# A change to a kernel

A Trainium2 kernel in raw Bass. Each change is traced through the code before it is run; then its result is given, and at the end why.

## The inputs

The reference program's inputs, by name, type and shape:

~~~text
x: float32 [8, 256, 512]
ctx_2048: float32 [8, 256, 512]
L0_attn_qkv_w: float32 [1536, 512]
L0_attn_qkv_b: float32 [1536]
L0_attn_gate_w: float32 [512, 512]
L0_attn_gate_b: float32 [512]
L0_attn_proj_w: float32 [512, 512]
L0_attn_proj_b: float32 [512]
L0_attn_norm_w: float32 [512]
L0_xattn_Wq: float32 [1024, 512]
L0_xattn_Wk: float32 [512, 128]
L0_xattn_Wv: float32 [512, 128]
L0_xattn_Wsk: float32 [512, 128]
L0_xattn_Wsv: float32 [512, 128]
L0_xattn_Wo: float32 [512, 512]
L0_ffn_base_w: float32 [512, 512]
L0_ffn_base_b: float32 [512]
L0_ffn_router_w: float32 [8, 512]
L0_ffn_router_b: float32 [8]
L0_ffn_lora_A: float32 [8, 512, 16]
L0_ffn_lora_B: float32 [8, 16, 512]
~~~

## The kernel

This version passes the check below. Parts that the changes do not touch are left out, as marked.

~~~python
from contextlib import ExitStack
import numpy as np
import concourse.bass as bass
from concourse import mybir
F32 = mybir.dt.float32
BF16 = mybir.dt.bfloat16
ALU = mybir.AluOpType
ACT = mybir.ActivationFunctionType
AX = mybir.AxisListType
P = 128
S = 32
NB, N, C = 8, 256, 512
T = N // P
KT = C // P
HA, DA = 16, 32
HT = P // DA
TOK = P // HA
GRP = P // TOK
# ... lines 19 to 25 left out
EARLY, LATE = 6, 4 + 2 + KVB + KT
BIG = -1.0e30
MAGIC = 12582912.0
EPS_RMS, EPS_LN = 1e-6, 1e-5
def constants():
    f = {}
# ... lines 32 to 58 stand in the diff
    b["rep"] = rep
    q, k = np.arange(S)[:, None], np.arange(S)[None, :]
    m = np.zeros((P, 2, 2, S))
    m[:S, 0] = np.where(k > q, 0.0, BIG)[:, None]
    m[:S, 1] = np.where(k <= q, 0.0, BIG)[:, None]
    b["mask_nat"] = m.reshape(P, -1)
    key = np.zeros((P, 2, 2, S))
    for r in range(2 * S):
        key[r, r // S, :, r % S] = 1
    b["key"] = key.reshape(P, -1)
    r = np.arange(2 * S)[:, None, None, None]
    qq = (np.arange(4)[:, None, None] * S + np.arange(S)[None, None, :])[None]
    ok = np.broadcast_to((qq - r >= 0) & (qq - r < WIN), (2 * S, 4, G, S))
    m = np.zeros((P, 4 * P))
    m[:2 * S] = np.where(ok, 0.0, BIG).reshape(2 * S, -1)
    b["mask_tr"] = m
    slope = (np.power(np.float32(2.0), (-8.0 * np.arange(HB, dtype=np.float32) / HB)) * np.float32(DB ** 0.5)).astype(np.float32)
    trunc = lambda v: (v.astype(np.float32).view(np.uint32) & 0xFFFF0000).view(np.float32)
    s1 = trunc(slope); s2 = trunc(slope - s1); s3 = slope - s1 - s2
    qx = np.zeros((HB, S)); qx[:, 3], qx[:, 4], qx[:, 5] = s1, s2, s3
    b["qx"] = np.broadcast_to(qx[None], (P, HB, S)).reshape(P, -1)
    kx = np.zeros((P, T, S)); kx[:, :, 0:3] = 1
    for t in range(T):
        kx[:, t, 3:6] = (np.arange(P) + P * t - N // 2)[:, None]
    b["kx"] = kx.reshape(P, -1)
    def pack(d):
# ... lines 85 to 87 left out
        return at, np.concatenate(list(d.values()), axis=1).astype(np.float32)
    return pack(f), pack(b)
def program(nc, d, out):
    (f_at, f_arr), (b_at, b_arr) = constants()
    ctx = ExitStack()
    with ctx:
        def sb(name, shape, dt=F32):
            return ctx.enter_context(nc.sbuf_tensor(name, shape, dt))
        class Signal:
            def __init__(self, name, per):
                self.sem = ctx.enter_context(nc.semaphore(name))
                self.per = per
            def upto(self, b, k=None):
                return self.per * b + (self.per if k is None else k)
            def __call__(self, eng, b, k=None):
                eng.wait_ge(self.sem, self.upto(b, k))
            def before(self, eng, b):
                if not (isinstance(b, int) and b == 0):
                    eng.wait_ge(self.sem, self.per * b)
        class Chain:
# ... lines 108 to 112 left out
            def link(self, ins):
                self.k += 1
                ins.then_inc(self.s.sem, 1)
                self.eng.wait_ge(self.s.sem, self.s.per * self.b + self.k)
            def end(self):
                assert self.k == self.s.per, (self.k, self.s.per)
        cf = sb("cf", [P, f_arr.shape[1]])
# ... lines 120 to 128 stand in the diff
        kx = bc("kx").rearrange("p (t c) -> p t c", t=T)
        qkv_sign = sb("qkv_sign", [P, KT, 3 * C], BF16)
        proj_sign = sb("proj_sign", [P, KT, C], BF16)
        base_t = sb("base_t", [P, KT, C])
        wq = sb("wq", [P, 2 * KT, C])
        wkv = sb("wkv", [P, 4, KT, P])
# ... lines 135 to 145 left out
        x_res = sb("x_res", [P, T, C])
        xq = sb("xq", [P, T, C], BF16)
        xq_t = sb("xq_t", [P, KT, N], BF16)
        st_a = sb("st_a", [P, 8, T])
        nat = sb("nat", [P, T, 3, C])
# ... lines 151 to 162 stand in the diff
        rinv_a = sb("rinv_a", [P, HA])
        out_a = sb("out_a", [P, T, C])
        q8 = out_a[:, :, :].rearrange("p t (n h) -> p t n h", h=HA)
        stats = sb("stats", [P, T, 6])
        mv_a = sb("mv_a", [P, T, 2])
# ... lines 168 to 201 left out
        ps = ctx.enter_context(nc.psum_tensor("ps", [P, 8, 512], F32))
        bank = lambda k: ps[:, k, :]
        bankb = lambda k: ps[:, k, :].bitcast(BF16)
# ... lines 205 to 227 left out
        xq_here = Signal("xq_here", 1)
        qkv_full = Signal("qkv_full", 6)
        nat_here = Signal("nat_here", 6)
        t8_here = Signal("t8_here", 6)
        vt_turn = Signal("vt_turn", 2)
# ... lines 233 to 239 stand in the diff
        s_max = Signal("s_max", 4)
        m_parts = Signal("m_parts", 2)
        m_turn = Signal("m_turn", 2)
        m_here = Signal("m_here", 2)
        st_full = Signal("st_full", 8)
        pa_here = Signal("pa_here", 8)
        oa_full = Signal("oa_full", 2)
        rec_full = Signal("rec_full", 1)
        outa_here = Signal("outa_here", 2)
# ... lines 249 to 313 left out
        def carried(eng, n):
            eng.sem_inc(carry[n], 1)
        ch = {n: Chain("ch_" + n, k) for n, k in dict(a1=2, a2=12, a3=4, a4=3, b1=4, b2=3, b3=2, b4=3, c1=15, c2=3).items()}
# ... lines 317 to 321 left out
        NEXT, A, B, C_ = -1, 0, 1, 2
# ... lines 323 to 336 left out
        def _(sp):
# ... lines 338 to 345 left out
            raw_load(1)
            sp.dma_start(cf[:, :], d["const_f"]).then_inc(const_in.sem, 16)
            early = [
                (qkv_bias[:, :], row(d["L0_attn_qkv_b"]).to_broadcast([P, 3 * C])),
                (proj_bias[:, :], row(d["L0_attn_proj_b"]).to_broadcast([P, C])),
# ... lines 351 to 357 stand in the diff
                if n == 1:
                    raw_load(2)
                sp.dma_start(dst, src).then_inc(w_in.sem, 16)
            raw_load(3)
            def late():
                raw_load(4)
                sp.dma_start(router_nat[:, :], d["L0_ffn_router_w"]).then_inc(rout_in.sem, 16)
                loads = [(wkv[:, n, :, :], d["L0_xattn_" + w].rearrange("(k p) n -> p k n", p=P))
                         for n, w in enumerate(("Wsk", "Wk", "Wsv", "Wv"))]
# ... lines 367 to 377 left out
            def a0(b):
                x_kept.before(sp, b)
                x_scaled.before(sp, b)
                a_max.before(sp, b)
                sp.dma_start(x_in[:, :, :], one(xv, b)).then_inc(x_here.sem, 16)
            def b1(b):
                ob_turn.before(sp, b)
                sp.dma_start(c_in[:, :, :], one(cv, b)).then_inc(c_here.sem, 16)
            def b2(b):
# ... lines 387 to 396 left out
            run(sp, [(NEXT, a0), (B, b2), (C_, c2), (A, b1)], late)
# ... lines 398 to 400 left out
        def _(pool):
# ... lines 402 to 408 left out
            def a0(b):
                a_max(pool, b)
                x_here(pool, b)
                x_round.before(pool, b)
                o_round.before(pool, b)
                carried(pool, "pool")
                for t in range(T):
                    ins = pool.tensor_scalar(y_a[:, t, :], x_in[:, t, :], st_a[:, 1, t:t + 1], 127.0, ALU.mult, ALU.mult)
                ins.then_inc(x_scaled.sem, 1)
            def a1(b):
                za_here.before(pool, b)
# ... lines 420 to 435 stand in the diff
                b_max(pool, b)
                x_round(pool, b)
                carried(pool, "pool")
                for t in range(T):
                    ins = pool.tensor_scalar(y_a[:, t, :], out_a[:, t, :], st_a[:, 5, t:t + 1], 127.0, ALU.mult, ALU.mult)
                ins.then_inc(o_scaled.sem, 1)
            def a4(b):
                va_here(pool, b)
                pool.tensor_tensor(rs_a[:, 3, :], rs_a[:, 2, :], neghalf, ALU.pow).then_inc(ra_here.sem, 1)
            def b4(b):
                vb_here(pool, b)
                pool.tensor_tensor(rs_b[:, 1, :], rs_b[:, 0, :], neghalf, ALU.pow).then_inc(rb_here.sem, 1)
            def c1(b):
                x2_turn(pool, b)
                for t in range(T):
                    ins = pool.tensor_tensor(z_c[:, t, :], x2[:, t, :], base_bias[:, :], ALU.add)
                ins.then_inc(x2_kept.sem, 1)
            def c2(b):
                vc_here(pool, b)
                pool.tensor_tensor(rs_c[:, 1, :], rs_c[:, 0, :], neghalf, ALU.pow).then_inc(rc_here.sem, 1)
            run(pool, [(A, a1), (C_, c1), (A, a3), (NEXT, a0), (C_, c2), (A, a4), (B, b4)])
        @block.scalar
        def _(act):
            act.dma_start(cb[:, 0:P], d["const_b"][:, 0:P]).then_inc(eye_in.sem, 16)
            act.dma_start(cb[:, P:], d["const_b"][:, P:]).then_inc(const_in.sem, 16)
# ... lines 461 to 465 left out
            for n in range(3):
                act.wait_ge(turned.sem, n + 1)
                act.activation(qkv_sign[:, :, n * C:(n + 1) * C].rearrange("p k (j o) -> p k j o", j=4),
                               ps[:, 2 * n:2 * n + 2, :].bitcast(BF16).rearrange("p b (k j o) -> p (b k) j o", k=2, j=4),
                               ACT.Copy).then_inc(kept.sem, 1)
            act.wait_ge(turned.sem, 4)
            act.activation(proj_sign[:, :, :].rearrange("p k (j o) -> p k j o", j=4),
                           ps[:, 6:8, :].bitcast(BF16).rearrange("p b (k j o) -> p (b k) j o", k=2, j=4),
                           ACT.Copy).then_inc(kept.sem, 1)
            def late():
                act.wait_ge(turned.sem, 5)
                act.activation(rl[:, :, 0:E], ps[:, 4, 0:KT * E].rearrange("p (k e) -> p k e", e=E), ACT.Copy).then_inc(kept.sem, 1)
                act.wait_ge(turned.sem, 6)
                act.activation(base_t[:, :, :], ps[:, 4:8, :], ACT.Copy).then_inc(kept.sem, 1)
            def a1(b):
                xq_turn(act, b)
                pr_full.before(act, b)
                act.activation(xq_t[:, :, :].rearrange("p k (t n) -> p t k n", t=T),
                               bankb(0).rearrange("p (t k n) -> p t k n", t=T, k=KT), ACT.Copy).then_inc(xq_here.sem, 1)
            def a1_q(b):
                qt_turn(act, b)
                act.activation(q_t[:, :, :], bank(1).rearrange("p (k n) -> p k n", k=KT), ACT.Copy).then_inc(qt_here.sem, 1)
            def a1_v(b):
                vt_turn(act, b)
                for t in range(T):
                    act.activation(v8t[t].rearrange("p (c a) d -> p a c d", a=HT),
# ... lines 492 to 504 stand in the diff
                act.activation(nat[:, t, 0, :], out_a[:, t, :], ACT.Square,
                               accum_out=st_a[:, 3, t:t + 1]).then_inc(sq_here.sem, 1)
            def a3_t(b):
                oq_turn(act, b)
                act.activation(xq_t[:, :, :].rearrange("p k (t n) -> p t k n", t=T),
                               bankb(0).rearrange("p (t k n) -> p t k n", t=T, k=KT), ACT.Copy).then_inc(oq_here.sem, 1)
            def b1_x1(b):
                for t in range(T):
                    x1_turn(act, b, t + 1)
                    act.activation(x1_t[:, :, t * P:(t + 1) * P], bank(6 + t).rearrange("p (k n) -> p k n", k=KT),
                                   ACT.Copy).then_inc(x1t_here.sem, 1)
            def b1_c(b):
                for t in range(T):
                    c_turn(act, b, t + 1)
                    act.activation(c_t[:, :, t * P:(t + 1) * P], bank(4 + t).rearrange("p (k n) -> p k n", k=KT),
                                   ACT.Copy).then_inc(ct_here.sem, 1)
            def b1_k(b, t):
# ... lines 522 to 524 left out
                else:
                    qb_turn.before(act, b)
                act.activation(kn[:, :, :, 0:DB], bank(4)[:, 0:2 * P].rearrange("p (s g d) -> p s g d", s=2, g=KVB),
                               ACT.Copy).then_inc(q_first.sem, 1)
            def b1_q(b, t):
# ... lines 530 to 532 left out
                act.activation(qn[:, :, 0:DB], bank(5).rearrange("p (h d) -> p h d", d=DB),
                               ACT.Copy).then_inc(q_first.sem, 1)
            def b1_keep(b, t):
                for n in range(4):
                    qb_turn(act, b, 6 * t + 2 + n + 1)
                    act.activation(qt_b[:, 4 * t:4 * t + 4, 2 * n:2 * n + 2, :].rearrange("p i g q -> p g i q"),
                                   bankb(6 + n % 2).rearrange("p (g i q) -> p g i q", g=2, i=4),
                                   ACT.Copy).then_inc(qb_act.sem, 1)
            def b2(b):
                mb_turn(act, b)
                act.activation(maxt_b[:, :, :], bankb(4)[0:3 * S, 0:2 * P].rearrange("p (a q) -> p a q", a=2),
                               ACT.Copy).then_inc(mb_here.sem, 1)
# ... lines 545 to 554 left out
            def b3_keep(b, r):
# ... lines 556 to 558 left out
                act.activation(o_tb[:, :, :], ps[:, 6:8, :].rearrange("p b (i n) -> p (b i) n", i=4),
                               ACT.Copy).then_inc(ob_here.sem, 1)
            def b4(b):
                of_turn(act, b)
                act.activation(o_fb[:, :, :].rearrange("p h (i q) -> p i h q", q=S),
                               ps[:, 6:8, :].rearrange("p b (i h q) -> p (b i) h q", h=G, q=S), ACT.Copy).then_inc(of_here.sem, 1)
            def c1_x2(b):
                for t in range(T):
                    x2_turn(act, b, t + 1)
                    act.activation(x2_t[:, :, t * P:(t + 1) * P], bank(6 + t).rearrange("p (k n) -> p k n", k=KT),
                                   ACT.Copy).then_inc(x2t_here.sem, 1)
# ... lines 570 to 572 left out
            def c2(b):
                gm_turn(act, b)
                act.activation(gm_t[:, :, :], bank(0)[:, 0:2 * P].rearrange("p (t n) -> p t n", t=T), ACT.Copy).then_inc(gmt_here.sem, 1)
            of = lambda f, n: lambda b: f(b, n)
            of = lambda f, *n: lambda b: f(b, *n)
            exps = lambda m: [(B, of(b3, m, 0)), (B, of(b3, m, 1))]
            run(act, [(B, b1_c), (C_, c1_x2), (B, b1_x1), (C_, c1), (A, a1_q), (B, of(b1_k, 0)), (B, of(b1_q, 0)),
                      (A, a1_v), (B, of(b1_k, 1)), (B, of(b1_keep, 0)), (B, of(b1_q, 1)), (B, of(b1_keep, 1)),
                      (A, of(a2_m, 0)), (A, of(a2_x, 0, range(4))), (A, of(a3_sq, 0)), (A, of(a2_m, 1)), (A, of(a2_x, 1, range(3))),
                      (B, b2), (A, of(a2_x, 1, [3]))] + exps(0) + [(A, of(a3_sq, 1)), (C_, c2)] + exps(1) + exps(2) + exps(3) + [(A, a3_t)]
                + [(B, of(b3, 4, 0)), (B, of(b3_keep, 0)), (B, of(b3, 4, 1))] + exps(5) + exps(6) + exps(7)
                + [(B, of(b3_keep, 1)), (NEXT, a1), (B, b4)], late)
        @block.tensor
        def _(pe):
            pe.wait_ge(eye_in.sem, 16)
            for n in range(4):
                pe.wait_ge(signed.sem, n + 1)
                for k in range(KT):
                    for j in range(4):
                        mm = pe.transpose(bankb(2 * n + k // 2)[:, (k % 2) * C + j * P:(k % 2) * C + (j + 1) * P],
                                          sgn[n % 2][:, j, k * P:(k + 1) * P], eyeb)
# ... lines 594 to 597 left out
            pe.matmul(bank(3)[:, 0:4], ones, abs_sums[:, :], start=True, stop=True).then_inc(total.sem, 1)
# ... lines 599 to 602 left out
            def late():
                pe.wait_ge(rout_in.sem, 16)
                for k in range(KT):
                    mm = pe.transpose(bank(4)[:, k * E:(k + 1) * E], router_nat[0:E, k * P:(k + 1) * P], eye[0:E, 0:E])
# ... lines 607 to 609 left out
                for k in range(KT):
                    for j in range(4):
                        mm = pe.transpose(bank(4 + k)[:, j * P:(j + 1) * P], raw[0][:, j, k * P:(k + 1) * P], eye)
# ... lines 613 to 615 left out
            def a1(b):
# ... lines 617 to 619 left out
                for t in range(T):
                    for k in range(KT):
                        mm = pe.transpose(bankb(0)[:, t * C + k * P:t * C + (k + 1) * P], xq[:, t, k * P:(k + 1) * P], eyeb)
                mm.then_inc(xq_turn.sem, 1)
            def a1_qkv(b, t, which=range(3)):
                if t == 0 and 0 in which:
                    xq_here(pe, b)
                    za_here.before(pe, b)
# ... lines 628 to 634 left out
            def a1_state(b):
                nat_here(pe, b, 4)
                for k in range(KT):
                    mm = pe.transpose(bank(1)[:, k * P:(k + 1) * P], nat[:, 1, 0, k * P:(k + 1) * P], eye)
# ... lines 639 to 644 left out
            def a1_v(b, t):
# ... lines 646 to 650 left out
                t8_here(pe, b, 3 * t + 3)
                carried(pe, "pe")
                for j in range(GRP):
                    c, a = j // HT, j % HT
                    mm = pe.transpose(bank(a)[:, (t * 4 + c) * DA:(t * 4 + c + 1) * DA],
                                      v8[a * S:(a + 1) * S, c * TOK:(c + 1) * TOK, :].rearrange("p n h -> p (n h)"),
# ... lines 657 to 691 stand in the diff
                        for a in range(HT):
                            mm = pe.matmul(bank(1)[a * S:(a + 1) * S, c * P:(c + 1) * P], ones[:, 0:S], p_a[:, c * HT + a, :],
                                           start=True, stop=True)
                    mm.then_inc(oa_full.sem, 1)
                    if t == 1:
                        for f in range(KT):
                            mm = pe.matmul(bank(2)[:, f * P:(f + 1) * P], q_t[:, f, :], kv_bd[:, f, :], start=True, stop=True)
                        mm.then_inc(rec_full.sem, 1)
            def a3_t(b):
                o_round(pe, b)
                for t in range(T):
                    for k in range(KT):
                        mm = pe.transpose(bankb(0)[:, t * C + k * P:t * C + (k + 1) * P], xq[:, t, k * P:(k + 1) * P], eyeb)
# ... lines 705 to 713 left out
            def b1_x1(b):
                x2t_here.before(pe, b)
                for t in range(T):
                    x1_here(pe, b, t + 1)
                    for k in range(KT):
                        mm = pe.transpose(bank(6 + t)[:, k * P:(k + 1) * P], x1[:, t, k * P:(k + 1) * P], eye)
                    mm.then_inc(x1_turn.sem, 1)
            def b1_c(b):
                c_here(pe, b)
                zb_here.before(pe, b)
                for t in range(T):
                    for k in range(KT):
                        mm = pe.transpose(bank(4 + t)[:, k * P:(k + 1) * P], c_in[:, t, k * P:(k + 1) * P], eye)
# ... lines 727 to 756 left out
            def b1_kt(b, t):
# ... lines 758 to 760 left out
                for half in range(2):
                    if t:
                        qb_act(pe, b, 3 + half)
                    for g in range(4):
                        for src in range(2):
                            o = bankb(6 + half)[:, g * C // 2:(g + 1) * C // 2].rearrange("p (c s k) -> p c s k", s=2, k=S)[:, :, src, :]
                            mm = pe.transpose(o, kn[:, src, 4 * half + g, :], eyeb)
                    mm.then_inc(qb_turn.sem, 1)
            def b1_qt(b, t, quarters):
                q_slots(pe, b, 2 * t + 2)
                for q in quarters:
# ... lines 772 to 775 left out
                    for g in range(2):
                        for hh in range(G):
                            o = bankb(6 + q % 2)[:, g * C:(g + 1) * C].rearrange("p (i h q) -> p i h q", i=4, h=G)[:, :, hh, :]
                            mm = pe.transpose(o, qn[:, (2 * q + g) * G + hh, :], eyeb)
                    mm.then_inc(qb_turn.sem, 1)
            def b2(b, i):
# ... lines 782 to 798 left out
            def b2_max(b):
                mb_parts(pe, b)
                for a in range(2):
                    mm = pe.transpose(bankb(4)[0:3 * S, a * P:(a + 1) * P], maxp_b[:, a, :, :, :].rearrange("p a i g -> p (a i g)"), eyeb)
                mm.then_inc(mb_turn.sem, 1)
            def b3_s(b, m, half):
# ... lines 805 to 828 left out
            def b3_back(b, r):
                ob_here(pe, b, r + 1)
                for i in range(QB):
                    k = 4 * r + i // 4 if r else 3 * (i // 4)
                    mm = pe.transpose(bank(k)[:, (i % 4) * P:(i % 4 + 1) * P], o_tb[:, i, :], eye)
                mm.then_inc(ob_turn.sem, 1)
            def b4_on(b):
                on_here(pe, b)
                for i in range(QB):
                    mm = pe.transpose(bank(6 + i // 4)[:, (i % 4) * P:(i % 4 + 1) * P], on_b[:, i, :, :].rearrange("p g d -> p (g d)"), eye)
# ... lines 839 to 844 left out
            def c1_x2(b):
                for t in range(T):
                    x2_here(pe, b, t + 1)
                    for k in range(KT):
                        mm = pe.transpose(bank(6 + t)[:, k * P:(k + 1) * P], x2[:, t, k * P:(k + 1) * P], eye)
# ... lines 850 to 856 left out
            def c2_gates(b):
                zc_here.before(pe, b)
                if isinstance(b, int) and b + 2 >= NB:
                    za_here(pe, NB - 1)
                else:
                    outa_here(pe, b + 2)
                gm_here(pe, b)
                for t in range(T):
                    mm = pe.transpose(bank(0)[:, t * P:(t + 1) * P], gm[:, t, :], eye)
# ... lines 866 to 873 left out
            of = lambda f, n: lambda b: f(b, n)
            of = lambda f, *n: lambda b: f(b, *n)
            def attend(m, *between):
                return [(B, of(b3_s, m, 0)), (B, of(b3_w, m - 1)), (B, of(b3_s, m, 1)), *between]
            run(pe, [(B, b1_c), (A, of(a1_qkv, 1)), (C_, c1_x2), (B, b1_x1), (C_, c1), (B, b1_v),
# ... lines 879 to 889 stand in the diff
                + attend(1, (C_, of(c2, 0, 0))) + attend(2, (C_, of(c2, 0, 1))) + attend(3, (A, a3_t), (C_, of(c2, 1, 0)))
                + attend(4, (C_, of(c2, 1, 1))) + attend(5, (A, of(a3, 0))) + attend(6, (A, of(a3, 1)), (B, of(b3_back, 0)))
                + attend(7)
                + [(B, of(b3_w, 7)), (NEXT, a1), (B, of(b3_back, 1)), (NEXT, of(a1_qkv, 0, [0])), (B, b4_on),
                   (NEXT, of(a1_qkv, 0, [1])), (B, of(b4, 0)), (B, of(b4, 1)), (NEXT, of(a1_qkv, 0, [2]))], late)
        @block.vector
        def _(dve):
            for n in range(4):
# ... lines 898 to 907 left out
            link0(dve.tensor_scalar(wscale[:, 0:1], wscale[:, 2:3], 1.0 / (3 * C * C), 1e-5, ALU.mult, ALU.max))
            link0(dve.tensor_scalar(wscale[:, 1:2], wscale[:, 3:4], 1.0 / (C * C), 1e-5, ALU.mult, ALU.max))
            link0(dve.tensor_scalar(wscale[:, 0:2], wscale[:, 0:2], 1.0 / 127.0, None, ALU.mult))
# ... lines 911 to 913 left out
            def a0(b):
# ... lines 915 to 918 left out
                c.link(dve.tensor_scalar(st_a[:, 0, :], st_a[:, 7, :], 1e-5, None, ALU.max))
                dve.reciprocal(st_a[:, 1, :], st_a[:, 0, :]).then_inc(a_max.sem, 1)
                c.link(dve.tensor_scalar(st_a[:, 2, :], st_a[:, 0, :], wscale[:, 0:1], None, ALU.mult))
                c.end()
            def a0_round(b):
                x_scaled(dve, b)
                oq_turn.before(dve, b)
                dve.tensor_scalar(xq[:, :, :], y_a[:, :, :], MAGIC, MAGIC, ALU.add, ALU.subtract).then_inc(x_round.sem, 1)
            def a1_nat(b, t, which=range(3)):
                for w in which:
                    qkv_full(dve, b, 3 * t + w + 1)
                    dve.scalar_tensor_tensor(nat[:, t, w, :], bank(1 + w), st_a[:, 2, t:t + 1], qkv_bias[:, w * C:(w + 1) * C],
                                             ALU.mult, ALU.add).then_inc(nat_here.sem, 1)
            def a1_t8(b, t, which):
                if t == 0:
                    x1_here.before(dve, b)
                for w in which:
                    dst = (q8[:, t, :, :], k8[:, t, :, :], v8[:, :, :])[w]
# ... lines 937 to 939 left out
                    dve.transpose(dst.rearrange("p n h -> p h n"), nat[:, t, w, :].rearrange("p (h d) -> p h d", d=DA)).then_inc(t8_here.sem, 1)
            def a1_state(b):
                kv_full(dve, b)
                for s in range(HT):
                    ins = dve.tensor_copy(kv_bd[s * S:(s + 1) * S, :, s * S:(s + 1) * S],
                                          bank(2)[s * S:(s + 1) * S, :].rearrange("p (k n) -> p k n", k=KT)[:, :, s * S:(s + 1) * S])
                ins.then_inc(kv_here.sem, 1)
            def a2_max(b, t):
# ... lines 948 to 965 stand in the diff
                    c.link(dve.transpose(out_a[:, t, :].rearrange("p (h d) -> p h d", d=DA), back(0)))
                    c.link(dve.reciprocal(rinv_a[:, :], sum_a[:, :, 0]))
                    ins = dve.tensor_tensor(out_a[:, t, :].rearrange("p (h d) -> p h d", d=DA),
                                            out_a[:, t, :].rearrange("p (h d) -> p h d", d=DA),
                                            rinv_a[:, :].unsqueeze(2).to_broadcast([P, HA, DA]), ALU.mult)
                    if t == 0:
                        ins.then_inc(outa_here.sem, 1)
                    else:
# ... lines 974 to 976 left out
                        dve.tensor_tensor(out_a[:, t, :], bank(2), out_a[:, t, :], ALU.add).then_inc(outa_here.sem, 1)
                        c.end()
            def a3(b):
                c = ch["a3"]; c.start(dve, b)
                sq_here(dve, b)
                dve.tensor_scalar(rs_a[:, 0, :], st_a[:, 3, :], 1.0 / C, EPS_RMS, ALU.mult, ALU.add).then_inc(ms_here.sem, 1)
                rms_here(dve, b)
                for t in range(T):
                    ins = dve.scalar_tensor_tensor(out_a[:, t, :], out_a[:, t, :], rs_a[:, 1, t:t + 1], norm_w[:, :], ALU.mult, ALU.mult)
                c.link(ins)
                c.link(dve.tensor_reduce(st_a[:, 7, :], out_a[:, :, :], AX.X, ALU.max, apply_absolute_value=True))
                c.link(dve.tensor_scalar(st_a[:, 4, :], st_a[:, 7, :], 1e-5, None, ALU.max))
                dve.reciprocal(st_a[:, 5, :], st_a[:, 4, :]).then_inc(b_max.sem, 1)
                c.link(dve.tensor_scalar(st_a[:, 6, :], st_a[:, 4, :], wscale[:, 1:2], None, ALU.mult))
# ... lines 991 to 993 left out
                dve.tensor_scalar(xq[:, :, :], y_a[:, :, :], MAGIC, MAGIC, ALU.add, ALU.subtract).then_inc(o_round.sem, 1)
            def a3_z(b):
                x_kept(dve, b)
                for t in range(T):
                    pr_full(dve, b, t + 1)
                    dve.scalar_tensor_tensor(out_a[:, t, :], bank(1 + t), st_a[:, 6, t:t + 1], x_res[:, t, :], ALU.mult, ALU.add).then_inc(za_here.sem, 1)
            def norm_stats(c, z, mv, rs, row, here):
                for t in range(T):
                    c.link(dve.bn_stats(stats[:, t, :], z[:, t, :]))
                carried(dve, "dve")
                for t in range(T):
                    ins = dve.bn_aggr(mv[:, t, :], stats[:, t, :])
                c.link(ins)
                dve.tensor_scalar(rs[:, row, :], mv[:, :, 1], EPS_LN, None, ALU.add).then_inc(here.sem, 1)
            def norm_apply(b, z, mv, rs, row, rstd, dst, done):
                rstd(dve, b)
                for t in range(T):
                    ins = dve.tensor_scalar(dst[:, t, :], z[:, t, :], mv[:, t, 0:1], rs[:, row + 1, t:t + 1], ALU.subtract, ALU.mult)
# ... lines 1012 to 1018 left out
            def a4(b):
                x2_here.before(dve, b)
# ... lines 1021 to 1024 left out
            def b1_k(b, t):
# ... lines 1026 to 1032 left out
                dve.tensor_tensor(kr, bank(4)[:, 0:2 * P].rearrange("p (h d) -> p h d", d=DB), k1[:, :, 0:DB], ALU.subtract).then_inc(q_read.sem, 1)
# ... lines 1034 to 1037 left out
                c.link(dve.tensor_copy(k1[:, :, DB:2 * DB], kr))
                dve.tensor_tensor(k1[:, :, 2 * DB:3 * DB], kr, k1[:, :, DB:2 * DB], ALU.subtract).then_inc(q_slots.sem, 1)
            def b1_q(b, t):
# ... lines 1041 to 1043 left out
                dve.tensor_tensor(qr, bank(5).rearrange("p (h d) -> p h d", d=DB), qn[:, :, 0:DB], ALU.subtract).then_inc(q_read.sem, 1)
# ... lines 1045 to 1049 left out
                c.link(dve.tensor_copy(qn[:, :, 3 * DB:4 * DB], qr))
                dve.tensor_tensor(qn[:, :, 5 * DB:6 * DB], qr, qn[:, :, 3 * DB:4 * DB], ALU.subtract).then_inc(q_slots.sem, 1)
                if t == T - 1:
                    c.end()
            def b1_keep(b, t):
                for n in range(2):
                    qb_turn(dve, b, 6 * t + n + 1)
                    dve.tensor_copy(kt_b[:, 4 * n:4 * n + 4, 4 * t:4 * t + 4, :],
                                    bankb(6 + n).rearrange("p (g c k) -> p g c k", g=4, c=4)).then_inc(kb_dve.sem, 1)
            def b2(b, i):
                cols = (min(i, 2) + 1) * 2 * S
                for half in range(2):
                    sb_full(dve, b, 2 * i + half + 1)
                    dve.tensor_reduce(max_b[:, 0, i, 4 * half:4 * half + 4],
                                      ps[:, 4 + 2 * half:6 + 2 * half, :].rearrange("p b (g n) -> p (b g) n", g=2)[:, :, 0:cols],
                                      AX.X, ALU.max).then_inc(sb_max.sem, 1)
            def b2_max(b):
                c = ch["b2"]; c.start(dve, b)
# ... lines 1068 to 1070 left out
                for a in range(2):
                    ins = dve.tensor_scalar(maxp_b[:, a, 0, :, :], m0[:, a], -1.0, None, ALU.mult)
                c.link(ins)
                for a in range(2):
                    ins = dve.scalar_tensor_tensor(m1[:, a], m0[:, a], -1.0, maxp_b[:, a, 0, :, :], ALU.mult, ALU.subtract)
                c.link(ins)
                for a in range(2):
                    ins = dve.tensor_copy(maxp_b[:, a, 1, :, :], m1[:, a])
                c.link(ins)
                for a in range(2):
                    ins = dve.tensor_tensor(maxp_b[:, a, 2, :, :], m1[:, a], maxp_b[:, a, 1, :, :], ALU.subtract)
                ins.then_inc(mb_parts.sem, 1)
                c.end()
            def b3(b, r):
# ... lines 1085 to 1093 left out
                c.link(ins)
                for n in range(2):
                    ins = dve.tensor_tensor(on_b[:, 4 * n:4 * n + 4, 4 * r:4 * r + 4, :], o[n][:, :, :, 0:DB],
                                            rinv_b[:, 4 * n:4 * n + 4, :].unsqueeze(3).to_broadcast([P, 4, 4, DB]), ALU.mult)
# ... lines 1098 to 1108 left out
            def b4_x2(b):
                y_sent.before(dve, b)
                norm_apply(b, x1, mv_b, rs_b, 0, rb_here, x2, x2_here)
            def c1(b):
# ... lines 1113 to 1116 left out
                rmp = ramp.unsqueeze(1).to_broadcast([P, T, E])
                pl = bank(0).rearrange("p (t n) -> p t n", t=T)
                c.link(dve.tensor_tensor(gr(0), pl[:, :, 0:E], router_bias[:, :].unsqueeze(1).to_broadcast([P, T, E]), ALU.add))
                c.link(dve.tensor_reduce(gs_c[:, 0, :], gr(0), AX.X, ALU.max))
                dve.tensor_tensor(gr(1), gr(0), wide(0), ALU.subtract).then_inc(lg_here.sem, 1)
                ex_here(dve, b)
                at = 2
                for n in range(2):
                    c.link(dve.tensor_reduce(gs_c[:, 1 + n, :], gr(at), AX.X, ALU.max))
                    c.link(dve.tensor_tensor(gr(3), gr(at), wide(1 + n), ALU.is_equal))
                    c.link(dve.tensor_tensor(gr(4), gr(3), rmp, ALU.mult))
                    c.link(dve.tensor_reduce(gs_c[:, 3, :], gr(4), AX.X, ALU.max))
                    c.link(dve.tensor_tensor(gr(6 + n), gr(4), wide(3), ALU.is_equal))
                    if n == 0:
                        c.link(dve.scalar_tensor_tensor(gr(5), gr(6), -2.0, gr(2), ALU.mult, ALU.add))
                        at = 5
                c.link(dve.tensor_tensor(gr(8), gr(6), gr(7), ALU.add))
                c.link(dve.tensor_tensor(gr(9), gr(8), gr(2), ALU.mult))
# ... lines 1135 to 1137 left out
                dve.scalar_tensor_tensor(gr(10), gr(9), SCALING, wide(5), ALU.mult, ALU.mult).then_inc(g1.sem, 1); g1(dve, b, 3)
                gm_turn.before(dve, b)
                for t in range(T):
                    ins = dve.tensor_tensor(gm[:, t, :].rearrange("p (e r) -> p e r", e=E), pl[:, t, E:E + P].rearrange("p (e r) -> p e r", e=E),
                                            g_c[:, 10, t, :].unsqueeze(2).to_broadcast([P, E, R]), ALU.mult)
# ... lines 1143 to 1150 left out
                zc_here(dve, b)
                norm_stats(c, z_c, mv_c, rs_c, 0, vc_here)
                c.end()
                norm_apply(b, z_c, mv_c, rs_c, 0, rc_here, z_c, y_here)
            of = lambda f, *n: lambda b: f(b, *n)
            of = lambda f, *n: lambda b: f(b, *n)
            run(dve, [(A, of(a1_t8, 0, (0, 1, 2))), (A, of(a1_nat, 1)), (A, of(a1_t8, 1, (0, 1))), (C_, c1),
                      (B, b1_v), (A, a1_state), (B, of(b1_k, 0)), (A, of(a1_t8, 1, (2,))), (B, of(b1_q, 0)), (B, of(b1_keep, 0)),
                      (B, of(b1_k, 1)), (B, of(b1_q, 1)), (B, of(b1_keep, 1)),
                      (A, of(a2_max, 0)), (B, of(b2, 0)), (B, of(b2, 1)), (B, of(b2, 2)), (B, of(b2, 3)), (A, of(a2_out, 0)),
                      (B, of(b2, 4)), (A, of(a2_max, 1)), (B, of(b2, 5)), (B, of(b2, 6)), (B, of(b2, 7)),
                      (B, b2_max), (A, of(a2_out, 1)), (A, a3), (NEXT, a0), (NEXT, a0_round), (C_, c2), (A, a3_z), (B, of(b3, 0)),
                      (A, a4_stats), (B, of(b3, 1)), (NEXT, of(a1_nat, 0, [0, 1])), (B, of(b4_z, 0)), (B, of(b4_z, 1)), (B, b4), (NEXT, of(a1_nat, 0, [2])), (B, b4_x2), (A, a4)])
_INS = ["x", "ctx_2048", "L0_attn_qkv_w", "L0_attn_qkv_b", "L0_attn_proj_w", "L0_attn_proj_b", "L0_attn_norm_w",
        "L0_xattn_Wq", "L0_xattn_Wk", "L0_xattn_Wv", "L0_xattn_Wsk", "L0_xattn_Wsv", "L0_xattn_Wo",
        "L0_ffn_base_w", "L0_ffn_base_b", "L0_ffn_router_w", "L0_ffn_router_b", "L0_ffn_lora_A", "L0_ffn_lora_B"]
def kernel(**inputs):
    import ml_dtypes
    import concourse.bacc as bacc
    from concourse.bass_utils import run_bass_kernel_spmd
    nc = bacc.Bacc("TRN2", target_bir_lowering=False, num_devices=1)
    (_, f_arr), (_, b_arr) = constants()
    arrays = {name: np.ascontiguousarray(inputs[name]) for name in _INS}
    arrays["const_f"] = f_arr
    arrays["const_b"] = b_arr.astype(ml_dtypes.bfloat16)
# ... lines 1176 to 1181 left out
~~~

## The check

Each version is built for the chip and then run in the instruction-level simulator with its race detector on. The run must end, and the outputs must be finite and agree with the reference within bounds. A version can fail by a data race, a semaphore race, a deadlock, NaN or inf, wrong values, a read of memory that it has not written, or a refusal by the build. The simulator fills memory that was never written with NaN and refuses most reads of bytes that still belong to an earlier tile. The race detector takes semaphore waits and drains, with what follows from them, as order. Queue order serves between TensorE's matmuls and transposes, except in the row-tile case below; on another engine it does not order a compute instruction's write after an earlier compute instruction's read, whatever the distance. It also counts as data races, when nothing orders them, two engines on one PSUM bank and 32-partition quadrant, reads included; two matmuls from different row tiles of one tiling mode into one bank and quadrant; and two Pool instructions in which different Q7 cores both read or both write the same 16 partitions, the cores being counted from each operand's start partition. A wait on an engine's compute instruction covers its earlier compute instructions. Most reads of SBUF or PSUM bytes last written under another tensor's name are refused, padding included.

## Change 1, to the kernel above

~~~diff
--- before.py
+++ after.py
@@ -32,27 +32,25 @@
     f["eye"] = np.eye(P)
     f["ones"] = np.ones((P, P))
     f["ramp"] = np.broadcast_to(np.arange(E, 0, -1.0), (P, E))
-    f["strip"] = np.repeat(np.eye(HT), S, axis=0)
     f["neghalf"] = np.full((P, 2), -0.5)
     b = {}
     b["eye"] = np.eye(P)
     tok = np.arange(P) // HA
-    sel = np.zeros((P, GRP, P))
-    for p in range(3):
-        for j in range(GRP):
-            sel[p * GRP + j, j, :] = 1
+    sel = np.zeros((HT, S, HT, P))
+    for c in range(HT):
+        sel[:, 3 * c:3 * c + 3, c, :] = 1
     for r in range(TOK):
-        sel[3 * GRP + r, :, :] = tok == r
+        sel[:, 3 * HT + r, :, :] = tok == r
     b["sel"] = sel.reshape(P, -1)
-    low = np.zeros((P, P))
+    low = np.zeros((P, HT, S))
     for r in range(TOK):
-        low[3 * GRP + r] = np.where(tok == r, 0.0, BIG)
-    b["maxt0"] = low
-    tokhot, other = np.zeros((P, P)), np.zeros((P, 4, P))
+        low[:, :, 3 * HT + r] = np.where(tok == r, 0.0, BIG)[:, None]
+    b["maxp0"] = low.reshape(P, -1)
+    tokhot, other = np.zeros((HT, S, P)), np.zeros((HT, S, 4, P))
     for r in range(TOK):
-        tokhot[r] = tok == r
-        other[r] = np.where(tok == r, 0.0, BIG)
-    b["tokhot"], b["other"] = tokhot, other.reshape(P, -1)
+        tokhot[:, r] = tok == r
+        other[:, r] = np.where(tok == r, 0.0, BIG)
+    b["tokhot"], b["other"] = tokhot.reshape(P, -1), other.reshape(P, -1)
     rep = np.zeros((P, P))
     for q in range(S):
         rep[q, q::S] = 1
@@ -120,9 +118,9 @@
         cb = sb("cb", [P, b_arr.shape[1]], BF16)
         fc = lambda n: cf[:, f_at[n][0]:f_at[n][0] + f_at[n][1]]
         bc = lambda n: cb[:, b_at[n][0]:b_at[n][0] + b_at[n][1]]
-        eye, ones, ramp, strip, neghalf = fc("eye"), fc("ones"), fc("ramp"), fc("strip"), fc("neghalf")
+        eye, ones, ramp, neghalf = fc("eye"), fc("ones"), fc("ramp"), fc("neghalf")
         eyeb, rep, key, mask_tr = bc("eye"), bc("rep"), bc("key"), bc("mask_tr")
-        sel = bc("sel").rearrange("p (h g) -> p h g", h=GRP)
+        sel = bc("sel").rearrange("p (c g) -> p c g", c=HT)
         tokhot, other = bc("tokhot"), bc("other")
         mask_nat = bc("mask_nat").rearrange("p (r k) -> p r k", r=2)
         qx = bc("qx").rearrange("p (h c) -> p h c", h=HB)
@@ -151,12 +149,12 @@
         y_a = nat[:, :, 1, :]
         q_t = sb("q_t", [P, KT, P])
         k8 = sb("k8", [P, T, S, HA])
-        q_bd = sb("q_bd", [P, 4, HT, P])
         v8t = [nat[:, t, t, :].rearrange("p (j d) -> p j d", j=GRP) for t in range(T)]
         kv_bd = sb("kv_bd", [P, KT, P])
         p_a = sb("p_a", [P, HA, P])
-        max_a = sb("max_a", [P, 3, HA])
-        maxp_a = sb("maxp_a", [P, 3, HA], BF16)
+        max_a = sb("max_a", [P, 2, HT, HT])
+        maxp_a = sb("maxp_a", [P, HT, S], BF16)
+        piece = [maxp_a[:, :, p:3 * HT:3] for p in range(3)]
         maxt_a = sb("maxt_a", [P, P], BF16)
         sum_a = sb("sum_a", [P, HA, DA])
         v8 = sum_a[:, :, :].rearrange("p a b -> p (a b)").rearrange("p (n h) -> p n h", h=HA)
@@ -233,7 +231,6 @@
         vt_here = Signal("vt_here", 2)
         qt_turn = Signal("qt_turn", 1)
         qt_here = Signal("qt_here", 1)
-        bd_here = Signal("bd_here", 2)
         kv_full = Signal("kv_full", 1)
         kv_here = Signal("kv_here", 1)
         s_full = Signal("s_full", 4)
@@ -351,7 +348,7 @@
                 (norm_w[:, :], row(d["L0_attn_norm_w"]).to_broadcast([P, C])),
                 (base_bias[:, :], row(d["L0_ffn_base_b"]).to_broadcast([P, C])),
                 (router_bias[:, :], row(d["L0_ffn_router_b"]).to_broadcast([P, E])),
-                (maxt_a[:, :], d["const_b"][:, b_at["maxt0"][0]:b_at["maxt0"][0] + P]),
+                (maxp_a[:, :, :], d["const_b"][:, b_at["maxp0"][0]:b_at["maxp0"][0] + P].rearrange("p (a s) -> p a s", a=HT)),
             ]
             assert len(early) == EARLY
             for n, (dst, src) in enumerate(early):
@@ -420,16 +417,6 @@
                 for t in range(T):
                     ins = pool.tensor_tensor(x_res[:, t, :], x_in[:, t, :], proj_bias[:, :], ALU.add)
                 ins.then_inc(x_kept.sem, 1)
-                for t in range(T):
-                    t8_here(pool, b, 3 * t + 1)
-                    if t:
-                        st_full(pool, b, 4)
-                    else:
-                        st_full.before(pool, b)
-                    carried(pool, "pool")
-                    for s in range(HT):
-                        ins = pool.tensor_scalar(q_bd[:, :, s, :], q8[:, t, :, :].rearrange("p (c n) h -> p c (n h)", c=4), strip[:, s:s + 1], 1.0, ALU.mult, ALU.mult)
-                    ins.then_inc(bd_here.sem, 1)
             def a3(b):
                 ms_here(pool, b)
                 pool.tensor_tensor(rs_a[:, 1, :], rs_a[:, 0, :], neghalf, ALU.pow).then_inc(rms_here.sem, 1)
@@ -492,13 +479,13 @@
                                    ps[:, 0:4, t * P:(t + 1) * P].rearrange("p a (c d) -> p a c d", c=4), ACT.Copy).then_inc(vt_here.sem, 1)
             def a2_m(b, t):
                 m_turn(act, b, t + 1)
-                act.activation(maxt_a[0:3 * GRP, :], bankb(3)[0:3 * GRP, 0:P], ACT.Copy).then_inc(m_here.sem, 1)
+                act.activation(maxt_a[:, :], bankb(3)[:, 0:P], ACT.Copy).then_inc(m_here.sem, 1)
             def a2_x(b, t, quarters):
                 for c in quarters:
                     st_full(act, b, 4 * t + c + 1)
                     if c == 0 and t == 1:
                         oa_full(act, b, 1)
-                    act.activation(p_a[:, c * HT:(c + 1) * HT, :], bank(c).rearrange("p (h n) -> p h n", h=HT),
+                    act.activation(p_a[:, c * HT:(c + 1) * HT, :], ps[:, 0:HT, c * P:(c + 1) * P],
                                    ACT.Exp, scale=DA ** -0.5).then_inc(pa_here.sem, 1)
             def a3_sq(b, t):
                 outa_here(act, b, t + 1)
@@ -657,35 +644,42 @@
                                       eye[a * S:(a + 1) * S, a * S:(a + 1) * S])
                 mm.then_inc(vt_turn.sem, 1)
             def a2_s(b, t, quarters):
-                    bd_here(pe, b, t + 1)
                     t8_here(pe, b)
-                    if t == 0:
-                        vt_here(pe, b)
+                    if 0 in quarters:
+                        if t == 0:
+                            vt_here(pe, b)
+                        else:
+                            outa_here(pe, b, 1)
+                        for a in range(HT):
+                            rows = slice(a * S, (a + 1) * S)
+                            pe.matmul(bank(a), tokhot[rows, :], other[rows, :], start=True, stop=False)
                     for c in quarters:
-                        if t and c == 0:
-                            outa_here(pe, b, 1)
-                        pe.matmul(bank(c), tokhot, other, start=True, stop=False)
+                        toks = slice(c * TOK, (c + 1) * TOK)
                         for a in range(HT):
-                            mm = pe.matmul(bank(c)[:, a * P:(a + 1) * P], q_bd[:, c, a, :],
-                                           k8[:, t, c * TOK:(c + 1) * TOK, :].rearrange("p n h -> p (n h)"),
-                                           start=False, stop=(a == HT - 1))
+                            rows = slice(a * S, (a + 1) * S)
+                            mm = pe.matmul(bank(a)[:, c * P:(c + 1) * P], q8[rows, t, toks, :].rearrange("p n h -> p (n h)"),
+                                           k8[rows, t, toks, :].rearrange("p n h -> p (n h)"), start=False, stop=(c == HT - 1))
                         if c % 2:
                             mm.then_inc(s_full.sem, 1)
             def a2_m(b, t):
                     m_parts(pe, b, t + 1)
                     carried(pe, "pe")
-                    pe.transpose(bankb(3)[0:3 * GRP, 0:P], maxp_a[:, :, :].rearrange("p a h -> p (a h)"), eyeb).then_inc(m_turn.sem, 1)
+                    pe.transpose(bankb(3)[:, 0:P], maxp_a[:, :, :].rearrange("p a s -> p (a s)"), eyeb).then_inc(m_turn.sem, 1)
             def a2_x(b, t, quarters):
                     m_here(pe, b, t + 1)
                     for c in quarters:
+                        toks = slice(c * TOK, (c + 1) * TOK)
                         for a in range(HT):
-                            pe.matmul(bank(c)[:, a * P:(a + 1) * P], sel[0:3 * GRP + TOK, c * HT + a, :], maxt_a[0:3 * GRP + TOK, :],
-                                      start=(a == 0), stop=False)
-                        pe.matmul(bank(c), k8[:, t, c * TOK:(c + 1) * TOK, :].rearrange("p n h -> p (n h)"),
-                                  q_bd[:, c, :, :].rearrange("p a n -> p (a n)"), start=False, stop=True).then_inc(st_full.sem, 1)
+                            rows = slice(a * S, (a + 1) * S)
+                            pe.matmul(bank(a)[:, c * P:(c + 1) * P], sel[rows, c, :], maxt_a[rows, :], start=(c == 0), stop=False)
+                        for a in range(HT):
+                            rows = slice(a * S, (a + 1) * S)
+                            mm = pe.matmul(bank(a)[:, c * P:(c + 1) * P], k8[rows, t, toks, :].rearrange("p n h -> p (n h)"),
+                                           q8[rows, t, toks, :].rearrange("p n h -> p (n h)"), start=False, stop=(c == HT - 1))
+                        mm.then_inc(st_full.sem, 1)
             def a2_v(b, t):
                     for c in range(4):
-                        pa_here(pe, b, 4 * t + max(c + 1, 2))
+                        pa_here(pe, b, 4 * t + c + 1)
                         for a in range(HT):
                             pe.matmul(bank(0)[a * S:(a + 1) * S, c * P:(c + 1) * P], v8t[t][:, c * HT + a, :],
                                       p_a[:, c * HT + a, :], start=True, stop=True)
@@ -879,11 +873,11 @@
                      (A, a1_state), (B, of(b1_k, 0)), (B, of(b1_q, 0)), (A, of(a1_v, 0)), (B, of(b1_kt, 0)), (A, of(a1_v, 1)),
                      (B, of(b1_k, 1)), (B, of(b1_q, 1, [0, 1, 2, 3])), (B, of(b1_qt, 0, [0, 1])), (B, of(b1_q, 1, [4, 5])),
                      (B, of(b1_qt, 0, [2])), (B, of(b1_q, 1, [6])), (B, of(b1_qt, 0, [3])), (B, of(b1_q, 1, [7])),
-                     (A, of(a2_s, 0, [2])), (B, of(b1_kt, 1)), (A, of(a2_s, 0, [3])), (B, of(b1_qt, 1, [0, 1])),
-                     (A, of(a2_s, 0, [0])), (B, of(b1_qt, 1, [2])), (A, of(a2_s, 0, [1])), (B, of(b1_qt, 1, [3])),
+                     (B, of(b1_kt, 1)), (A, of(a2_s, 0, [0, 1])), (B, of(b1_qt, 1, [0, 1])),
+                     (A, of(a2_s, 0, [2, 3])), (B, of(b1_qt, 1, [2])), (B, of(b1_qt, 1, [3])),
                      (B, of(b2, 0)), (A, of(a2_m, 0)), (A, of(a2_x, 0, [0])), (B, of(b2, 1)), (A, of(a2_x, 0, [1])),
                      (B, of(b2, 2)), (A, of(a2_x, 0, [2])), (A, of(a2_x, 0, [3])), (A, of(a2_v, 0)), (B, of(b2, 3)),
-                     (A, of(a2_s, 1, [2, 3])), (B, of(b2, 4)), (A, of(a2_s, 1, [0, 1])), (B, of(b2, 5)), (A, of(a2_m, 1)),
+                     (A, of(a2_s, 1, [0, 1, 2, 3])), (B, of(b2, 4)), (B, of(b2, 5)), (A, of(a2_m, 1)),
                      (A, of(a2_x, 1, [0])), (B, of(b2, 6)),
                      (A, of(a2_x, 1, [1])), (B, of(b2, 7)), (A, of(a2_x, 1, [2])), (B, b2_max), (A, of(a2_x, 1, [3])),
                      (A, of(a2_v, 1)), (B, of(b3_s, 0, 0)), (B, of(b3_s, 0, 1)), (C_, c2_gates)]
@@ -948,18 +942,18 @@
                     c = ch["a2"]
                     if t == 0:
                         c.start(dve, b)
-                    for n, k in enumerate((2, 0)):
+                    for n in range(2):
                         s_full(dve, b, 2 * t + n + 1)
-                        dve.tensor_reduce(max_a[:, 0, k * HT:(k + 2) * HT], ps[:, k:k + 2, :].rearrange("p b (h n) -> p (b h) n", h=HT),
+                        dve.tensor_reduce(max_a[:, 0, :, 2 * n:2 * n + 2],
+                                          ps[:, 0:HT, 2 * n * P:2 * (n + 1) * P].rearrange("p a (c n) -> p a c n", c=2),
                                           AX.X, ALU.max).then_inc(s_max.sem, 1)
                     s_max(dve, b, 2 * t + 2)
-                    c.link(dve.tensor_scalar(maxp_a[:, 0, :], max_a[:, 0, :], -1.0, None, ALU.mult))
-                    c.link(dve.scalar_tensor_tensor(max_a[:, 1, :], max_a[:, 0, :], -1.0, maxp_a[:, 0, :], ALU.mult, ALU.subtract))
-                    c.link(dve.tensor_copy(maxp_a[:, 1, :], max_a[:, 1, :]))
-                    dve.tensor_tensor(maxp_a[:, 2, :], max_a[:, 1, :], maxp_a[:, 1, :], ALU.subtract).then_inc(m_parts.sem, 1)
+                    c.link(dve.tensor_scalar(piece[0], max_a[:, 0, :, :], -1.0, None, ALU.mult))
+                    c.link(dve.scalar_tensor_tensor(max_a[:, 1, :, :], max_a[:, 0, :, :], -1.0, piece[0], ALU.mult, ALU.subtract))
+                    c.link(dve.tensor_copy(piece[1], max_a[:, 1, :, :]))
+                    dve.tensor_tensor(piece[2], max_a[:, 1, :, :], piece[1], ALU.subtract).then_inc(m_parts.sem, 1)
             def a2_out(b, t):
                     c = ch["a2"]
-                    bd_here(dve, b)
                     oa_full(dve, b, t + 1)
                     back = lambda k: bank(k).rearrange("p (n h) -> p h n", h=HA)
                     c.link(dve.transpose(sum_a[:, :, :], back(1)))
~~~

### Trace

1. The diff, hunk by hunk.
- Constants: `strip` goes. `sel` becomes (HT,S,HT,P), `maxt0` becomes `maxp0` (HT,S), and `tokhot`/`other` are repeated per 32-row strip.
- Views: `sel` is viewed as [P,4,128].
- SBUF: `q_bd` goes, `max_a` is [P,2,4,4], `maxp_a` is [P,4,32], and `piece[p]` is a stride-3 view.
- Semaphore `bd_here` goes, and an early load now fills `maxp_a`.
- Pool `a1` loses the `q_bd` writes and their waits.
- ACT `a2_m` copies all 128 rows. ACT `a2_x` reads `ps[:, 0:HT, c*P:(c+1)*P]`.
- PE `a2_s` and `a2_x` use 32-row strips, with strip `a` going to bank `a` and quarter `c` to columns c*128; `a2_m` transposes to all 128 rows. `a2_v` waits on `4*t+c+1`.
- PE order: quarters 0,1 then 2,3 for t=0, and all four together for t=1.
- DVE `a2_max` reads banks 0..3 in column halves. `a2_out` loses `bd_here`.

2. Constants, by hand. P=128, S=32, HA=16, HT=4, TOK=8. For strip a and quarter c, `sel` has ones on rows 3c..3c+2, and rows 12..19 hold `tok == r`. `piece[p]` picks s = p, p+3, p+6, p+9, so piece p of quarter c sits at s=3c+p, the row that `sel` opens. Rows 12..19 of each strip come from `maxp0` with 0 or BIG, and no piece writes them. Rows 20..31 are zero in both tables. The transpose of `maxp_a` writes 128 rows and the ACT copy takes 128, so nothing unwritten is read in `maxt_a`. The values agree.

3. Does the score product still mean the same? `q8[rows, t, toks, :]` is 32 x (8*16)=128 and `k8` has the same shape. After the 32x32 transposes partition a*32+d holds feature d of strip a's tokens, so K=32 contracts over d. The opening matmul contributes `tokhot` x `other`, giving 0 on equal tokens and BIG elsewhere. Both operands start at 0/32/64/96, so the row tile is legal. The output is 128 columns at c*128 of a 512-column bank. No legality fault appears.

4. Row tiles in one bank: in `a2_s`, `pe.matmul(bank(a), tokhot[rows, :], ...)` and the products of strip a all go to bank a. Row tile 0 only touches bank 0, row tile 3 only bank 3. The same holds in `a2_x` and in the earlier `a1_v` transposes (`bank(a)`, rows a). No two row tiles share a bank, so that rule is kept.

5. Accumulation bits: `a2_s` has one `start=True` per bank over all 512 columns, and every later matmul adds. In `a2_x`, `start=(c == 0)` clears the bank once at c=0. At c=1..3 the bits of those columns are clear, so the first matmul overwrites and the product then adds. Per the Trainium skill's PSUM page a start clears the whole 2 KiB bank's bits, and only c=0 does so here. The sums are right.

6. Life of `q8`, which lies in `out_a`. PE now reads it up to `a2_x` of t. The next writer is DVE `dve.transpose(out_a[:, t, :]...)` in `a2_out(t)`, after `oa_full(dve, b, t + 1)`. That increment sits on a later PE matmul in `a2_v(t)` and covers the reads. `a2_out(0)` writes only t=0. The loss of `bd_here` there is covered. The waits in lines 937-939 are left out.

7. The banks between PE and DVE, t=0. PE order: `a2_s(0,[0,1])`, `b1_qt(1,[0,1])`, `a2_s(0,[2,3])`. The first call writes its products to banks 0..3, columns 0..255, and `if c % 2: mm.then_inc(s_full.sem, 1)` raises s_full to 1 of this item after c=1. DVE `a2_max(0)`, n=0, waits `s_full(dve, b, 1)` and then reads `ps[:, 0:HT, 0:256]`, that is banks 0..3 on all 128 partitions. Does PE hold c=2,3 until that read ends? The waits of `a2_s` are `t8_here(pe, b)` and, only for `0 in quarters`, `vt_here` or `outa_here`. For [2,3] only `t8_here` remains, already met. So PE writes columns 256..511 of banks 0..3 with nothing ordering it after the reduce.

8. Could DVE be held back by something in front of `a2_max(0)`? It follows `b1_keep(1)`, which waits `qb_turn` at 6+1+1=8. The PE counterpart is `b1_kt(1)` (two increments after six for t=0), and that stands before `a2_s(0,[0,1])`. So DVE may reach the reduce as soon as s_full is 1. Could PE be held by DVE between the two calls? `b1_qt(1,[0,1])` has `q_slots` at 4, raised in DVE's `b1_q(1)`, which is before `a2_max`; lines 772-775 are left out. Even an unseen wait there would not settle t=1.

9. t=1 on PE is one call, `a2_s(1,[0,1,2,3])`. The loop goes c=0, c=1 with increment (s_full 3), then c=2 at once: its first matmul writes bank 0 columns 256..383. Inside the loop there is no wait at all. DVE n=0 of t=1 waits `s_full(dve, b, 3)` and reads banks 0..3. The read and the c=2,3 writes are printed in full and unordered. Different columns do not help: the Trainium skill's PSUM page makes the conflict bank times 32-partition quadrant, whatever the address, and all quadrants are shared. In the old form quarters 2,3 lay in banks 2,3, and the reduce of these left banks 0,1 to PE, so this is new.

10. The same between PE and ACT. PE `a2_x(0,[0])` increments st_full to 1; ACT then reads `ps[:, 0:HT, 0:128]`, banks 0..3. PE goes on to `a2_x(0,[1])`, whose only wait is `m_here(pe, b, t + 1)`, already met, and writes banks 0..3 columns 128..255. Unordered again, and likewise for c=2 and 3. Further, `a2_v` at c=0 waits `pa_here` 4t+1 and writes `bank(0)` and `bank(1)`, while ACT's reads for c=1..3 also cover banks 0 and 1. For t=0, c=1, matmuls into bank 0 columns 128..255 come after pa_here 2, but the c=0 write has no order against the c=1 exp. Here c=0's rewrite starts a group in a bank still being read.

11. Weighing. Build: the printed operands are legal and SBUF shrinks. Values: steps 2, 3 and 5 agree. No wait lost its increment in the printed lines. The bank conflict remains: step 9 has it with every deciding line printed, and the detector asks for order rather than timing. Steps 7 and 10 show the same pattern at t=0 and against ACT. The forecast is a data race on PSUM banks 0..3, met first between the PE score matmuls and the DVE max reduce.

Verdict before the run: it fails with a data race (chance of passing: 3 in 100).

### Result

The version failed with a data race.

~~~text
PsumBankConflict: PSUM bank conflict (core 0): DVE READ(ps) and the earlier PE WRITE(ps) both use PSUM bank 0, partitions 0-31, and nothing orders them: the earlier instruction is PE instruction #174 and engine DVE is only synchronized with PE instructions through #169.
Prior Instruction I-1341 :  PE Matmult out=[dt.float32@ps_set+384:[[4096, 128], [1, 128]]] in=[dt.float32@k8_set+384:[[1024, 32], [1, 128]], dt.float32@out_a_set+384:[[1024, 32], [1, 128]]] start_tensor_calc=False stop_tensor_calc=True tile_size=(32, 128) tile_position=(0, 0) 
Current Instruction I-5174 : DVE TensorReduce wait:S[s_full]>=1 out=[dt.float32@max_a_set:[[32, 128], [4, 4], [1, 2]]] in=[dt.float32@ps_set:[[4096, 128], [512, 4], [128, 2], [1, 128]]] op=AluOpType.max axis=AxisListType.X  update:S[s_max]++1
~~~

## Trying a fix

Steps 7, 9 and 10 found it. DVE I-5174 waits only `s_full>=1` and reads banks 0 to 3, while PE I-1341 (#174) writes `ps_set+384`, quarter c=3 of bank 0; DVE is synchronized through #169. The exp reads and the `a2_v` writes need whole-set waits too.

~~~diff
--- before.py
+++ after.py
@@ -483,5 +483,5 @@
             def a2_x(b, t, quarters):
                 for c in quarters:
-                    st_full(act, b, 4 * t + c + 1)
+                    st_full(act, b, 4 * t + 4)
                     if c == 0 and t == 1:
                         oa_full(act, b, 1)
@@ -680,5 +680,5 @@
             def a2_v(b, t):
                     for c in range(4):
-                        pa_here(pe, b, 4 * t + c + 1)
+                        pa_here(pe, b, 4 * t + 4)
                         for a in range(HT):
                             pe.matmul(bank(0)[a * S:(a + 1) * S, c * P:(c + 1) * P], v8t[t][:, c * HT + a, :],
@@ -944,5 +944,5 @@
                         c.start(dve, b)
                     for n in range(2):
-                        s_full(dve, b, 2 * t + n + 1)
+                        s_full(dve, b, 2 * t + 2)
                         dve.tensor_reduce(max_a[:, 0, :, 2 * n:2 * n + 2],
                                           ps[:, 0:HT, 2 * n * P:2 * (n + 1) * P].rearrange("p a (c n) -> p a c n", c=2),
~~~

Each reader now starts after the last matmul of all four banks, and `a2_v` after the last exp. The new wait of ACT at t=1 reaches past PE `b2_max`, which needs DVE but, by the printed lines, no later ACT step, so no cycle appears. The totals of the semaphores stay. Left-out waits, such as the one on the early load of `maxp_a` before DVE writes it, are the remaining risk. Chance of passing: 82 in 100.

The patched version passed the check.

The pass confirms that whole-set waits close the conflict without a deadlock, though not on a chip; no hunk was tested alone. The patch cures the fault and keeps the 32-row strips. It gives up the overlap of the exps, and of the reduce at t=0, with later quarters; no printed wait now uses the partial counts of `s_full`, `st_full` and `pa_here` in these phases. The early load of `maxp_a` raised no report.

## Why change 1 failed

The rule, from the check, goes by PSUM bank and 32-partition quadrant, so disjoint columns do not separate two engines. Before the change each quarter had its own bank: the reduce took finished banks by `ps[:, k:k + 2, :]`, the exp took `bank(c)`, and `max(c + 1, 2)` held `a2_v` until banks 0 and 1 were read.

A chip is harmed when the accesses overlap: the Trainium skill's "PSUM — Partial Sum Buffer" page gives `PSUM_COLLISION`, status 1004 and mostly wrong read data, even at disjoint columns. Not run on a chip.

The trace in hindsight. Step 7 decided it, and the message names its pair. Step 9 calls the t=1 pair unordered without a condition: it is unordered for item 0, in whose step no `b2` runs, but not for the later items. In the printed order of DVE, `(B, of(b2, 4))` stands before `(A, of(a2_max, 1))`, and it waits for `sb_full` at 9 and 10. By the numbering of those waits, PE raises these counts in its own `b2(4)`, whose body is left out and which comes after `a2_s(1, [0, 1, 2, 3])`. A wait on an engine's compute instruction covers its earlier compute instructions, so where `b2(4)` runs in the same step the reduce at t=1 already follows all four quarters; for item 0 the patch's higher `s_full` count matters at t=1 as well as at t=0. Step 8 left open whether hidden lines in `b1_qt` hold PE; the result settles only that nothing orders the reported pair, which is of item 0, where no `b1_qt` runs between the two calls. Step 10's conflict between PE and ACT is likely real but was not reported. The patched version closes it too: each exp waits for `st_full` at `4 * t + 4`, and `a2_v` for `pa_here` at `4 * t + 4`.

To carry over. When a change swaps which loop index selects the PSUM bank and which the columns, recheck every partial-completion semaphore: after each increment, any further PE write to a bank and quadrant that its reader touches must be ordered, either after the read or, by a later count or another wait of the reader, before it.
